# A change to a kernel

A Trainium2 kernel in raw Bass. Each change is traced through the code before it is run; then its result is given, and at the end why.

## The inputs

From the reference program:

~~~python
kernel_name = 'mk_perceiver_d1_seqx_r4_7f30c4'
~~~

The reference program's inputs, by name, type and shape:

~~~text
x: float32 [16, 64, 256]
ctx_1024: float32 [16, 1024, 256]
L0_xattn_cos: float32 [1024, 32]
L0_xattn_sin: float32 [1024, 32]
L0_xattn_ln_lat_g: float32 [256]
L0_xattn_ln_lat_b: float32 [256]
L0_xattn_ln_ctx_g: float32 [256]
L0_xattn_ln_ctx_b: float32 [256]
L0_xattn_Wq: float32 [256, 1024]
L0_xattn_Wkv: float32 [256, 2048]
L0_xattn_Wo: float32 [1024, 256]
L0_xattn_bo: float32 [256]
L0_attn_Wqkv: float32 [768, 256]
L0_attn_bqkv: float32 [768]
L0_attn_Wout: float32 [256, 256]
L0_attn_bout: float32 [256]
L0_attn_proj: float32 [16, 16, 64]
L0_ffn_Wg: float32 [256, 8]
L0_ffn_W1: float32 [8, 256, 1024]
L0_ffn_b1: float32 [8, 1024]
L0_ffn_W2: float32 [8, 1024, 256]
L0_ffn_b2: float32 [8, 256]
~~~

## The kernel

This version passes the check below. Parts that the changes do not touch are left out, as marked.

~~~python
from contextlib import ExitStack
import numpy as np
import concourse.bass as bass
from concourse import mybir
F32 = mybir.dt.float32
F32R = mybir.dt.float32r
U32 = mybir.dt.uint32
I32 = mybir.dt.int32
ALU = mybir.AluOpType
ACT = mybir.ActivationFunctionType
P = 128
B, N, D = 16, 64, 256
S = 1024
H, DH = 16, 64
HALF = DH // 2
INNER = H * DH
KC = D // P
PAIRS = H // 2
ST = S // P
TOK = B * N
TT = TOK // P
STEPS = B * PAIRS
QUADS = STEPS // 4
HT = ST // 2
HALF_S = S // 2
TILES = B * ST
EPS = 1e-5
CLIP = 11.0
SCALE = DH ** -0.5
LOW, HIGH = float(np.exp(-CLIP)), float(np.exp(CLIP))
F = 1024
FT = F // P
E = 8
# ... lines 34 to 40 left out
AH, AD, AM = 16, 16, 64
# ... lines 42 to 44 left out
def build(nc, x, ctx_1024, cos, sin, lat_g, lat_b, ctx_g, ctx_b, Wq, Wkv, Wo, bo, Wqkv, bqkv, Wout, bout, proj,
          Wg, W1, b1, W2, b2, out):
    with ExitStack() as ctx:
        def sem(name):
            return ctx.enter_context(nc.semaphore(name))
        def sb(name, shape, dt=F32, scope=ctx):
            return scope.enter_context(nc.sbuf_tensor(name, shape, dt))
# ... lines 52 to 55 left out
        l_parts = sb("l_parts", [P, 4])
# ... lines 57 to 62 left out
        raw = sb("raw", [P, 2, ST, D])
        fill = sb("fill", [P, D + 2])
        with ExitStack() as turning:
            xt = sb("xt", [P, D // HALF, HT, HALF], F32, turning)
            kr_third = sb("kr_third", [P, S], F32, turning)
        wout_raw = sb("wout_raw", [P, KC, D])
        bo_all = sb("bo_all", [P, D])
# ... lines 70 to 74 left out
        vecs2 = sb("vecs2", [P, E * FT + 4])
# ... lines 76 to 79 left out
        before = sb("before", [P, TT + 1, E])
# ... lines 81 to 83 left out
        xattn = ctx.enter_context(ExitStack())
# ... lines 85 to 87 left out
        ctab = sb("ctab", [P, S], F32, xattn)
        stab = sb("stab", [P, S], F32, xattn)
        with ExitStack() as rounding:
            ct_read = sb("ct_read", [P, 3, 2, KC, HALF_S], F32, rounding)
        ct = sb("ct", [P, 3, 2, KC, HALF_S], F32R, xattn)
        xc = sb("xc", [P, 3, 2, HT, D], F32R, xattn)
        with ExitStack() as first:
# ... lines 95 to 98 left out
            cs_raw = sb("cs_raw", [P, 2, ST, HALF], F32, first)
# ... lines 100 to 106 left out
            sb("between", [P, 1312 + S], F32, first)
# ... lines 108 to 110 left out
        zt = sb("zt", [P, KC, 512], F32, xattn)
        lsum = sb("lsum", [P, 4 * N], F32, xattn)
        o_part = sb("o_part", [P, 4 * N], F32, xattn)
# ... lines 114 to 121 stand in the diff
        xattn.close()
        wqkv_raw = raw[:, 1, 0:6]
        lin = ctx.enter_context(ExitStack())
        with ExitStack() as middle:
# ... lines 126 to 131 left out
        with ExitStack() as middle:
# ... lines 133 to 142 left out
        with ExitStack() as middle:
# ... lines 144 to 193 left out
        l_rows = nc.dram_tensor("l_rows", [2, 2, P], F32, kind="Internal").ap()
        x_turned = nc.dram_tensor("x_turned", [KC, P, HALF_S], F32, kind="Internal").ap()
        acc = out.rearrange("b n d -> (b n) d")
        bank = ctx.enter_context(nc.psum_tensor("bank", [P, 8, 512], F32))
        flat = bank[:].rearrange("p a b -> p (a b)")
# ... lines 199 to 205 stand in the diff
        bias_ld, lsum_ld = sem("bias_ld"), sem("lsum_ld")
        bias_ps, bias_done, wv_done = sem("bias_ps"), sem("bias_done"), sem("wv_done")
        vec2_ld, wout_ld, misc_ld, b2_ld, proj_ld = (sem(n) for n in ("vec2_ld", "wout_ld", "misc_ld", "b2_ld", "proj_ld"))
# ... lines 209 to 230 left out
        vec_done = sem("vec_done")
# ... lines 232 to 236 left out
        crep_done, tab_ps, tab_done = sem("crep_done"), sem("tab_ps"), sem("tab_done")
        q_ps, q_act = sem("q_ps"), sem("q_act")
        stats_done, rstd_done, shift_done, xhat_done = (sem(n) for n in ("stats_done", "rstd_done", "shift_done", "xhat_done"))
        xt_done, xt_moved = sem("xt_done"), sem("xt_moved")
        xT_ps, ctf_done, ct_hi_done, ct_lo_done, x_hi_done, x_lo_done = sem("xT_ps"), sem("ctf_done"), sem("ct_hi_done"), sem("ct_lo_done"), sem("x_hi_done"), sem("x_lo_done")
        k_ps, kw_done, ku_done, kr_done = sem("k_ps"), sem("kw_done"), sem("ku_done"), sem("kr_done")
        sw_ld = [sem(f"sw_ld{i}") for i in range(2)]
        s_ps, exp_done, clamp_done, p_hi_done, p_lo_done = sem("s_ps"), sem("exp_done"), sem("clamp_done"), sem("p_hi_done"), sem("p_lo_done")
        z_ps, zt_done, o_ps, o_half, o_sum, o_done = (
            sem(n) for n in ("z_ps", "zt_done", "o_ps", "o_half", "o_sum", "o_done"))
        part_hi_done, part_lo_done, h_split = sem("part_hi_done"), sem("part_lo_done"), sem("h_split")
        y_ps, y_done, bo_ld, x2_ld, xbo_done = (sem(n) for n in ("y_ps", "y_done", "bo_ld", "x2_ld", "xbo_done"))
        def wait(eng, s, count):
            if count > 0:
                eng.wait_ge(s, count)
        def there(j):
            return 0 <= j < STEPS
        def due(j, first):
            return j >= first and (j - first) % 4 == 0 and (j - first) // 4 < QUADS
        def expert_of(eng, g):
            return eng.value_load(group_expert[0:1, g:g + 1], min_val=0, max_val=E - 1)
        def tile_at(n):
            return n // HT % 3, n % HT
        def tile_cols(whole, t):
            return whole.rearrange("p k (i t s) -> p k i t s", t=HT, s=HALF)[:, :, :, t]
        def by_tile(whole):
            return whole.rearrange("p (t i s) -> p t i s", t=HT, s=HALF)
# ... lines 264 to 266 left out
        def half_written(j):
            if j == 1:
                return 2
            return (j + 9) // 4 if j >= 3 and j % 4 == 3 and (j + 9) // 4 < 2 * B else 0
# ... lines 271 to 277 stand in the diff
            return 2 * (j // PAIRS) + j % 4 // 2
        def pairs_of(j):
            return [j % PAIRS // 4 * 4 + j % 2 * 2 + a for a in range(2)]
        def last_key(h):
            return h // 2 * PAIRS + 5 + h % 2 * 2
        def step_part(whole, j):
            return whole[:, j // 2 % 2, j % 2].rearrange("p t c -> p (t c)")
        def quad_cols(n):
            return n // 2 * N, n % 2 * 4
        def hT(g, f):
            return raw[:, 1, g % 2 * 4 + f // 2, f % 2 * ROWS:(f % 2 + 1) * ROWS]
# ... lines 289 to 296 left out
        def wq_high(n):
            return wq_part(p_hi, n)
        def wq_low(n):
            return wq_part(p_lo, n)
# ... lines 301 to 310 left out
        def _(sp):
# ... lines 312 to 335 left out
            def step(j):
                h = half_written(j)
                if h:
                    sp.wait_ge(xt_done, HT * (h - 1))
                    wait(sp, xt_moved, 80 * (h - 2))
                    for i in range(4):
                        sp.dma_start(x_turned[:, :, i * P:(i + 1) * P].rearrange("c (k p) s -> p (c k) s", p=HALF),
                                     xt[i * HALF:(i + 1) * HALF].rearrange("p k t s -> p k (t s)")).then_inc(xt_moved, 16)
                if due(j, 6):
                    n = (j - 6) // 4
# ... lines 346 to 373 stand in the diff
                sp.dma_start(wv[P - 1:P, KC - 1, i * 512:(i + 1) * 512], bias_rows[HALF * i:HALF * i + 1, :]).then_inc(bias_ld, 16)
            for j in range(STEPS + 5):
                step(j)
# ... lines 377 to 382 left out
                if j in (STEPS - 14, STEPS - 12):
                    i = (j - STEPS + 14) // 2
                    half = slice(i * TT // 2, (i + 1) * TT // 2)
                    sp.wait_ge(x_lo_done, TILES - 2 * ST + (i + 1) * HT)
                    sp.wait_ge(xt_done, TILES - 3 * ST + (i + 1) * HT)
                    sp.dma_start(raw[:, 0, half], x.rearrange("b n d -> (b n) d").rearrange("(t p) d -> p t d", p=P)[:, half]).then_inc(x2_ld, 16)
# ... lines 389 to 393 left out
                if j in (STEPS - 5, STEPS - 4):
                    half = slice((j - STEPS + 5) * PAIRS // 2, (j - STEPS + 6) * PAIRS // 2)
                    sp.wait_ge(z_ps, STEPS - PAIRS)
# ... lines 397 to 452 left out
        def _(pool):
# ... lines 454 to 464 left out
            for c in range(2):
# ... lines 466 to 468 left out
                pool.tensor_tensor(xl_vpe[:, t], xl_mom[:, t, 1], eps, ALU.add).then_inc(xl_var, 1)
                pool.wait_ge(xl_var, 3 * c + 1)
                pool.tensor_tensor(xl_sum[:, t], xl_vpe[:, t], eps, ALU.mult).then_inc(xl_var, 1)
                pool.wait_ge(xl_var, 3 * c + 2)
                pool.tensor_tensor(xl_vpe[:, t], xl_sum[:, t], xl_mom[:, t, 1], ALU.add).then_inc(xl_var, 1)
# ... lines 474 to 476 left out
                pool.tensor_tensor(xl_sum[:, t], xl_mom[:, t, 0], xl_rsd[:, t], ALU.mult).then_inc(xl_nmr_done, 1)
                pool.wait_ge(xl_nmr_done, 2 * c + 1)
                pool.tensor_scalar(xl_nmr[:, t], xl_sum[:, t], -1.0, None, ALU.mult).then_inc(xl_nmr_done, 1)
            def step(j):
                if there(j + 2):
# ... lines 482 to 488 stand in the diff
                    i = n % 2
                    pool.wait_ge(stats_done, 2 * (n + 1))
                    if n >= ST + 2:
                        pool.wait_ge(xhat_done, n - 1)
                    pool.tensor_tensor(ve[:, i:i + 1], mv[:, i, 1:2], consts[:, 3:4], ALU.add).then_inc(rstd_done, 1)
                    pool.wait_ge(rstd_done, 2 * n + 1)
                    pool.tensor_tensor(rstd[:, i:i + 1], ve[:, i:i + 1], consts[:, 2:3], ALU.pow).then_inc(rstd_done, 1)
                if there(j + 4):
                    n, t = tile_at(j + 4)
                    pool.wait_ge(x_hi_done, j + 5)
                    pool.tensor_tensor(xc[:, n, 1, t, 0:D - 1], raw[:, (j + 4) // ST % 2, (j + 4) % ST, 0:D - 1], xc[:, n, 0, t, 0:D - 1].bitcast(F32),
                                       ALU.subtract).then_inc(x_lo_done, 1)
# ... lines 501 to 509 left out
            for c in range(2):
# ... lines 511 to 513 left out
                pool.tensor_tensor(xl_vpe[:, t], xl_mom[:, t, 1], consts[:, 3:4].to_broadcast([P, ST // 2]), ALU.add).then_inc(rstd_done, ST // 2)
                pool.wait_ge(rstd_done, (2 * c + 1) * ST // 2)
                pool.tensor_tensor(xl_rsd[:, t], xl_vpe[:, t], consts[:, 2:3].to_broadcast([P, ST // 2]), ALU.pow).then_inc(rstd_done, ST // 2)
            constants()
# ... lines 518 to 524 stand in the diff
                        at = b * (AD + 1) + AD
                        pool.memset(vbd[b * N:(b + 1) * N, :, :, at:at + 1], 1.0).then_inc(vbd_ones, 1)
                        pool.wait_ge(vbd_ones, b + 2)
            def moment_scale(c, t):
                pool.wait_ge(l_stats[c], t + 1)
                pool.tensor_tensor(vpe[:, c, t:t + 1], mom[:, c, t, 1:2], cvec[:, 1:2], ALU.add).then_inc(l_var[c], 1)
                pool.wait_ge(l_var[c], t + 1)
                pool.tensor_tensor(rsd[:, c, t:t + 1], vpe[:, c, t:t + 1], cvec[:, 0:1], ALU.pow).then_inc(l_rstd[c], 1)
            def output_bias(t):
# ... lines 534 to 536 left out
                pool.tensor_tensor(raw[:, 0, t], raw[:, 0, t], bout_all[:], ALU.add).then_inc(x1b_done, 1)
# ... lines 538 to 573 left out
        def _(act):
# ... lines 575 to 592 left out
            def sum_out(n, c):
                act.wait_ge(z_ps, 4 * n + 3 + c)
                wait(act, o_ps, n)
                if n == 0:
                    act.wait_ge(wv_done, 2)
                if c == KC - 1:
                    wait(act, lsum_ld, 64 * n - 48)
                act.copy(zt[:, c], psZ[c]).then_inc(zt_done, 1)
            def normalised(j):
                for n in stats_at(j - 1):
                    i = n % 2
                    x_ = raw[:, n // ST % 2, n % ST]
                    act.wait_ge(shift_done, n + 1 - ST)
                    if n == ST:
                        act.wait_ge(xhat_done, ST)
                    act.activation(x_, x_, ACT.Identity, bias=shift[:, i:i + 1], scale=rstd[:, i:i + 1]).then_inc(xhat_done, 1)
            def rows_high(j):
                if there(j + 4):
                    n, t = tile_at(j + 4)
                    act.wait_ge(xhat_done, j + 5)
                    if t == 0 and j + 4 >= 3 * HT:
                        h = (j + 4) // HT - 3
                        act.wait_ge(z_ps, h // 2 * PAIRS + h % 2 * 2 + 6)
                    act.copy(xc[:, n, 0, t, 0:D - 1], raw[:, (j + 4) // ST % 2, (j + 4) % ST, 0:D - 1]).then_inc(x_hi_done, 1)
            def context_high(t):
                n, at = tile_at(t)
                low = tile_cols(low_as_read(n), at)
                act.wait_ge(xT_ps, t + 1)
                for k in range(KC):
                    last = act.activation(low[:, k], psT[:, k * P:(k + 1) * P].rearrange("p (i s) -> p i s", s=HALF), ACT.Identity,
                                          bias=vecs[:, 3, k:k + 1], scale=vecs[:, 2, k:k + 1])
                last.then_inc(ctf_done, 1)
                act.wait_ge(ctf_done, t + 1)
                act.copy(tile_cols(ct[:, n, 0], at), low).then_inc(ct_hi_done, 1)
            def half_high(h):
                low = low_as_read(h)
                act.wait_ge(xt_moved, 80 * (h - 1))
                for k in range(KC):
                    last = act.activation(low[:, k], low[:, k], ACT.Identity, bias=vecs[:, 3, k:k + 1], scale=vecs[:, 2, k:k + 1])
# ... lines 632 to 643 stand in the diff
                    n = (j - 8) // 4
                    act.wait_ge(o_ps, n + 1)
# ... lines 646 to 669 stand in the diff
                        act.wait_ge(xT_ps, j + 3)
                    else:
# ... lines 672 to 674 left out
                    act.dma_start(raw[:, b % 2, tiles], ctx_1024[b].rearrange("(p t) d -> p t d", t=ST)[:, tiles]).then_inc(ctx_ld[i], 16)
                if there(j) and j % 4 == 0:
# ... lines 677 to 679 left out
                if j in (STEPS - 10, STEPS - 9):
                    r = j - STEPS + 10
                    act.wait_ge(xt_moved, 80 * (2 * B - 3) + 64)
                    for h in range(2):
                        act.dma_start(wout_raw[:, r, h * P:(h + 1) * P].rearrange("p (g d) -> p g d", d=AD),
                                      Wout[r * P:(r + 1) * P, :].rearrange("p (g h d) -> p h g d", h=2, d=AD)[:, h]).then_inc(wout_ld, 16)
# ... lines 686 to 702 stand in the diff
                act.copy(w[:, :, c * P:(c + 1) * P], bank[:, n % 2, 0:D].rearrange("p (k c) -> p k c", k=KC)).then_inc(lw_done, 1)
            def queries(g, c):
                act.wait_ge(q_ps, PAIRS * c + g + 1)
                act.copy(qo[:, g, c * 512:(c + 1) * 512], q_bank(g, c)).then_inc(q_act, 1)
            def latents_high(u):
                act.wait_ge(latT_done, TT // 2 + u + 1)
                act.copy(lat_part(0, u), latT[:, :, (TT // 2 + u) * P:(TT // 2 + u + 1) * P]).then_inc(part_hi_done, 1)
            def latents_normalised(t):
                act.wait_ge(xl_nmr_done, 2 * (t // (TT // 2)) + 2)
                act.activation(xl[:, t], xl[:, t], ACT.Identity, bias=xl_nmr[:, t:t + 1], scale=xl_rsd[:, t:t + 1]).then_inc(xl_norm_act, 1)
            latents_normalised(2)
            latents_normalised(3)
            act.wait_ge(vec_done, 1)
            for t in range(TT // 2):
                lat_turned(t)
            act.copy(bcol[:], vecs[:, 3].unsqueeze(2).to_broadcast([P, KC, HALF])).then_inc(vec_done, 1)
# ... lines 719 to 721 left out
            for n in range(PAIRS // 2):
                act.copy(wq_high(n), wq_raw[:, :, n * 2 * P:(n + 1) * 2 * P]).then_inc(part_hi_done, 1)
            key_weights(0)
            key_weights(1)
            for g in range(7):
                queries(g, 0)
                if g < TT // 2:
                    lat_turned(TT // 2 + g)
# ... lines 730 to 760 stand in the diff
                act.wait_ge(qk_ps, t + 1)
                for r in range(4):
                    last = act.activation(qkT[:, t % 2, r], bank[:, 7, r * P:(r + 1) * P], ACT.Identity, bias=vecs2[:, E * FT + r:E * FT + r + 1])
                last.then_inc(qk_done, 1)
            def features(t):
                act.wait_ge(f_ps, t + 1)
                for x_, to in enumerate((feat_q, feat_k)):
                    act.activation(to[:, t % 2], bank[:, 0:4, x_ * 2 * P:(x_ + 1) * 2 * P].rearrange("p r (b c) -> p r b c", b=2), ACT.Relu).then_inc(f_done, 1)
            def attention_turned(t):
# ... lines 770 to 772 left out
                act.copy(attT[:, t % 2].rearrange("p b c -> p (b c)"), bank[:, 5, 0:D]).then_inc(attT_done, 1)
            def input_turned(t):
                act.wait_ge(xfT_ps, t + 1)
                act.copy(xfT[:, t % 2], bank[:, 5, D:2 * D]).then_inc(xfT_done, 1)
            def gap_turned(t):
                act.wait_ge(gap_done, t + 1)
                act.activation(gate[:, 1, t:t + 1], gate[:, 0, t:t + 1], ACT.Exp).then_inc(gap_exp, 1)
            def second_rows(t):
                act.wait_ge(xn_done[1], t + 1)
                act.copy(xn_all[:, 1, t, 0:D], xn_all[:, 0, t, 0:D]).then_inc(second_done, 1)
# ... lines 783 to 841 left out
        def _(dve):
# ... lines 843 to 874 left out
            def shifts(j):
                for n in stats_at(j - 1):
                    i = n % 2
                    dve.wait_ge(rstd_done, 2 * (n + 1))
                    if n >= ST + 2:
                        dve.wait_ge(xhat_done, n - 1)
                    dve.scalar_tensor_tensor(out=shift[:, i:i + 1], in0=mv[:, i, 0:1], scalar=-1.0, in1=rstd[:, i:i + 1],
                                             op0=ALU.mult, op1=ALU.mult).then_inc(shift_done, 1)
            def counted(j):
                for n in stats_at(j):
                    b, t = n // ST, n % ST
                    if t % 2 == 0:
                        dve.wait_ge(ctx_ld[t // 2], 16 * (b + 1))
                    dve.bn_stats(bst[:, n % 2], raw[:, b % 2, t]).then_inc(stats_done, 1)
                    dve.wait_ge(stats_done, 2 * n + 1)
                    dve.bn_aggr(mv[:, n % 2], bst[:, n % 2]).then_inc(stats_done, 1)
            def blocks_turned(j):
                for n in stats_at(j - 2):
                    dve.wait_ge(xhat_done, n + 1)
                    if n % HT == 0:
                        wait(dve, xt_moved, 80 * (n // HT - 3) + 64)
                    dve.transpose(xt[:, :, n % HT], raw[:, n // ST % 2, n % ST].rearrange("p (k s) -> p k s", s=HALF)).then_inc(xt_done, 1)
# ... lines 897 to 903 stand in the diff
            def added(n):
                dve.wait_ge(o_half, n + 1)
                dve.tensor_tensor(o_part[:], out_bank(n, 0), o_part[:], ALU.add).then_inc(o_sum, 1)
            def divided(n):
                at, g = quad_cols(n)
                dve.wait_ge(o_sum, 2 * n + 2)
                dve.wait_ge(lsum_ld, 64 * n + 64)
                dve.tensor_tensor(qo[:, g:g + 4, at:at + N], o_part[:].rearrange("p (g n) -> p g n", n=N),
                                  lsum[:].rearrange("p (g n) -> p g n", n=N), ALU.mult).then_inc(o_done, 1)
# ... lines 913 to 931 stand in the diff
                dve.tensor_tensor(tile_cols(ct[:, n, 1], at), tile_cols(low_as_read(n), at), tile_cols(ct[:, n, 0], at).bitcast(F32), ALU.subtract).then_inc(ct_lo_done, 1)
            def half_low(h):
# ... lines 934 to 962 stand in the diff
                if t % HT == 0:
                    dve.wait_ge(xl_nmr_done, 2 * (t // HT) + 2)
                dve.bn_stats(xl_st6[:, t], raw[:, 0, t]).then_inc(stats_done, 1)
                dve.wait_ge(stats_done, 2 * t + 1)
                dve.bn_aggr(xl_mom[:, t], xl_st6[:, t]).then_inc(stats_done, 1)
            def query_weights_low(n):
                dve.wait_ge(part_hi_done, n + 1)
                dve.tensor_tensor(wq_low(n), wq_raw[:, :, n * 2 * P:(n + 1) * 2 * P], wq_high(n).bitcast(F32), ALU.subtract).then_inc(part_lo_done, 1)
            def latents_low(u):
                dve.wait_ge(part_hi_done, PAIRS // 2 + u + 1)
                dve.tensor_tensor(lat_part(1, u), latT[:, :, (TT // 2 + u) * P:(TT // 2 + u + 1) * P], lat_part(0, u).bitcast(F32),
                                  ALU.subtract).then_inc(part_lo_done, 1)
            for n in range(ST):
                dve.wait_ge(rstd_done, (n // HT + 1) * ST)
# ... lines 977 to 991 stand in the diff
            def moments(c, t):
                dve.bn_stats(st6[:, c, t], raw[:, 0, t]).then_inc(l_bn[c], 1)
                dve.wait_ge(l_bn[c], t + 1)
                dve.bn_aggr(mom[:, c, t], st6[:, c, t]).then_inc(l_stats[c], 1)
            def normalise(c, t):
# ... lines 997 to 1000 left out
                to = xn_all[:, 0, t, 0:D] if c else xn[:, t % 2]
                dve.tensor_scalar(to, raw[:, 0, t], mom[:, c, t, 0:1], rsd[:, c, t:t + 1], ALU.subtract, ALU.mult).then_inc(xn_done[c], 1)
            def projected(t):
                dve.wait_ge(y_ps, t + 1)
                dve.tensor_tensor(raw[:, 0, t], y_bank(t), raw[:, 0, t], ALU.add).then_inc(y_done, 1)
# ... lines 1006 to 1066 left out
            def slots(t):
                gates(t)
                dve.wait_ge(rank_ps, t + 1)
                dve.tensor_tensor(of_slot[:, t], bank[:, 7, 0:E], slot_0[:], ALU.add).then_inc(slot_step, 1)
                dve.wait_ge(slot_step, 3 * t + 1)
                dve.tensor_tensor(slot_of[:, t], pick[:, :, t], of_slot[:, t].unsqueeze(1).to_broadcast([P, TOPK, E]), ALU.mult).then_inc(slot_step, 1)
                dve.wait_ge(slot_step, 3 * t + 2)
                dve.tensor_reduce(slot_f[:, :, t], slot_of[:, t], mybir.AxisListType.X, ALU.add).then_inc(slot_step, 1)
                dve.wait_ge(slot_step, 3 * t + 3)
                dve.tensor_copy(slot[:, :, t], slot_f[:, :, t]).then_inc(slot_done, 1)
            def constants():
# ... lines 1078 to 1085 left out
                dve.tensor_scalar(slot_0[:], iota[:, 0:E], float(TOK), -1.0, ALU.mult, ALU.add)
                dve.tensor_scalar(group_steps[:], iota[:, 0:TOK // ROWS], float(ROWS), None, ALU.mult)
                dve.tensor_scalar(group_full[:], iota[:, 0:TOK // ROWS], float(ROWS), float(ROWS), ALU.mult, ALU.add)
# ... lines 1089 to 1113 stand in the diff
            normalise(0, 0)
            divided(QUADS - 2)
            inverted(QUADS - 1)
# ... lines 1117 to 1120 left out
            def group_experts(rows_of, thresholds, op, first, n, done, early=None):
# ... lines 1122 to 1126 left out
                dve.tensor_reduce(n_exp[:, 0], n_over[:], mybir.AxisListType.X, ALU.add).then_inc(count_done, 1)
                dve.wait_ge(count_done, done + 2)
                if early is not None:
                    dve.tensor_tensor(n_exp[:, 0], n_exp[:, 0], early, ALU.add).then_inc(count_done, 1)
                    done += 1
                    dve.wait_ge(count_done, done + 2)
                dve.tensor_tensor(n_upto[:], n_exp[:, 0].unsqueeze(1).to_broadcast([P, E, E]), upto[:], ALU.mult).then_inc(count_done, 1)
                dve.wait_ge(count_done, done + 3)
                dve.tensor_reduce(n_exp[:, 1], n_upto[:], mybir.AxisListType.X, ALU.add).then_inc(count_done, 1)
# ... lines 1136 to 1284 left out
        def _(pe):
# ... lines 1286 to 1306 left out
            def scores(j):
                if there(j):
# ... lines 1309 to 1312 left out
                    for t in range(HT):
                        for a, g in enumerate(pairs_of(j)):
                            for c in range(2):
                                cols = slice(a * 512 + t * P + c * N, a * 512 + t * P + (c + 1) * N)
# ... lines 1317 to 1321 left out
            def keys(j):
                if there(j):
                    h = half_of(j)
                    for a, g in enumerate(pairs_of(j)):
                        w = slice(g * P, (g + 1) * P)
                        wait(pe, ku_done, 2 * (j - 1) + a + 1)
                        if a == 0:
                            pe.wait_ge(ct_lo_done, HT * (h + 1))
                        parts = [(l, r, k) for k in range(KC) for l, r in ((wk_hi, 0), (wk_hi, 1), (wk_lo, 0))]
                        for m, (l, r, k) in enumerate(parts):
                            last = pe.matmul(psK[:, a * 512:(a + 1) * 512], l[:, k, w], ct[:, h % 3, r, k], start=(m == 0), stop=(m == len(parts) - 1))
                        last.then_inc(k_ps, 1)
# ... lines 1334 to 1340 left out
            def sums(j):
                if there(j):
                    h, c = j // 2, j % 2
                    n, f, i = h // 2, h % 2, h % 2
                    slot_ = (h // 4 * 2 + f) % 3
                    cols = slice(c * P, (c + 1) * P)
                    pe.wait_ge(p_lo_done, 2 * h + 2)
                    pe.wait_ge(x_lo_done, HT * (h // 4 * 2 + f + 1))
                    if f == 0:
                        wait(pe, zt_done, 2 * (n - 1) + c + 1)
                    if j == 0:
                        pe.wait_ge(consts_done, 1)
                    if j <= 1:
                        pe.wait_ge(q_act, 2 * PAIRS - 1 + j)
                    if slot_ == 2:
                        pe.wait_ge(consts_done, 2)
                    parts = [(t, l, r) for t in range(HT) for l, r in ((0, p_hi), (1, p_hi), (0, p_lo))]
                    for m, (t, l, r) in enumerate(parts):
                        last = pe.matmul(psZ[c], xc[:, slot_, l, t, cols], r[:, i, :, t], start=(f == 0 and m == 0), stop=(f == 1 and m == len(parts) - 1),
                                         skip_group_check=True)
                    last.then_inc(z_ps, 1)
            def outputs(n):
# ... lines 1363 to 1369 stand in the diff
                    pe.wait_ge(xnT_done, 1)
                if n == 0:
# ... lines 1372 to 1383 left out
            def two_steps(j):
                if due(j, 8):
# ... lines 1386 to 1396 stand in the diff
                    pe.wait_ge(latT_done, (c + 1) * TT // 2)
                    if c == 0:
# ... lines 1399 to 1415 left out
            def biases():
                pe.wait_ge(wv_ld, 16)
                pe.wait_ge(vec_done, 2)
                pe.wait_ge(latT_done, TT // 2)
                for k in range(KC):
                    for c in range(2):
                        last = pe.matmul(bank[c * HALF:(c + 1) * HALF, 4, :], bcol[:, k], wv[:, k, c * 512:(c + 1) * 512], start=(k == 0), stop=(k == KC - 1))
# ... lines 1423 to 1436 left out
            keys(0)
            keys(1)
            turn_context(7)
            queries(7, 0)
            queries(0, 1)
# ... lines 1442 to 1457 stand in the diff
                if n == 0:
                    pe.wait_ge(wout_ld, 64)
                if n == 1:
                    pe.wait_ge(vec_done, 3)
                if n >= 2:
                    pe.wait_ge(lw_done, n - 1)
                if n in (2, 5):
                    pe.wait_ge(wqkv_ld[n // 5], 16)
                for k in range(KC):
                    w, c = (wout_raw, n) if n < 2 else (wqkv_raw, n - 2)
                    last = pe.transpose(bank[:, n % 2, k * P:(k + 1) * P], w[:, c, k * P:(k + 1) * P], ident[:])
                last.then_inc(lw_ps, 1)
            def project_heads(t, first, end):
                if first == 0 and t == 0:
                    pe.wait_ge(ku_done, 2 * STEPS)
# ... lines 1473 to 1490 left out
            for j in range(2, STEPS - 4, 2):
                two_steps(j)
            outputs(QUADS - 3)
# ... lines 1494 to 1519 stand in the diff
            turn(0)
            sums(STEPS - 1)
# ... lines 1522 to 1556 left out
            def products(t):
                pe.wait_ge(f_done, 2 * (t + 1))
                for g in range(APAIRS):
                    for b in range(2):
                        for h in range(2):
                            rows, cols = slice(h * AM, (h + 1) * AM), slice(b * N, (b + 1) * N)
# ... lines 1563 to 1750 left out
~~~

## The check

Each version is built for the chip and then run in the instruction-level simulator with its race detector on. The run must end, and the outputs must be finite and agree with the reference within bounds. A version can fail by a data race, a semaphore race, a deadlock, NaN or inf, wrong values, a read of memory that it has not written, or a refusal by the build. The simulator fills memory that was never written with NaN and refuses most reads of bytes that still belong to an earlier tile.

## Change 1, to the kernel above

~~~diff
--- before.py
+++ after.py
@@ -114,8 +114,10 @@
         kw = sb("kw", [P, 2, S], F32, xattn)
         kr = sb("kr", [P, 2, S], F32, xattn)
         ksw = sb("ksw", [P, 2, S], F32, xattn)
-        pr = sb("pr", [P, S], F32, xattn)
+        kr_fourth = sb("kr_fourth", [P, S], F32, xattn)
         p_hi = sb("p_hi", [P, 2, 2, HT, D], F32R, xattn)
+        with ExitStack() as rounding:
+            pr = sb("pr", [P, 2, 2, HT, D], F32, rounding)
         p_lo = sb("p_lo", [P, 2, 2, HT, D], F32R, xattn)
         xl = raw[:, 1]
         qo = sb("qo", [P, PAIRS, TOK], F32, xattn)
@@ -199,7 +201,6 @@
         psK, psS = flat[:, 0:1024], flat[:, 1024:2048]
         psZ, psT = (bank[:, 6], bank[:, 7]), bank[:, 5]
         heads = (bank[:, 2:4], bank[:, 4:6])
-        pr_by_head = pr[:].rearrange("p (t h c) -> p h t c", h=2, c=P)
         wq_ld, wk_ld, wv_ld, wo_ld, cs_ld, vec_ld, w_last_ld = (sem(n) for n in ("wq_ld", "wk_ld", "wv_ld", "wo_ld", "cs_ld", "vec_ld", "w_last_ld"))
         x_ld = [sem(f"x_ld{i}") for i in range(2)]
         ctx_ld = [sem(f"ctx_ld{i}") for i in range(4)]
@@ -271,7 +272,7 @@
         def low_as_read(h):
             return ct_read[:, h % 3, 1]
         def kr_at(j):
-            return kr_third[:] if j % 3 == 2 else kr[:, j % 3]
+            return (kr_third[:], kr[:, 0], kr[:, 1], kr_fourth[:])[j % 4]
         def out_bank(n, r):
             return bank[:, r, 0:4 * N] if n < QUADS - 2 else (bank[:, 5, D:D + 4 * N], bank[:, 3, 0:4 * N])[r]
         def half_of(j):
@@ -346,28 +347,29 @@
                     sp.wait_ge(zt_done, 2 * n + 2)
                     wait(sp, lsum_ld, 64 * n)
                     sp.dma_start(l_parts[:], zt[P - 1:P, KC - 1].rearrange("o (p e) -> o p e", e=4)).then_inc(lsum_ld, 16)
+                if there(j + 4):
+                    i = j % 2
+                    sp.wait_ge(kw_done, 2 * (j + 5))
+                    wait(sp, kr_done, j + 3)
+                    for r in range(4):
+                        to, of = r * HALF, (r ^ 1) * HALF
+                        sp.dma_start(ksw[to:to + HALF, i], kw[of:of + HALF, i]).then_inc(sw_ld[i], 16)
+                if due(j, 7):
+                    n = (j - 7) // 4
+                    sp.wait_ge(o_sum, 2 * n + 1)
+                    sp.dma_start(l_rows.rearrange("q h (p e) -> (q h p) e", e=4), l_parts[:]).then_inc(lsum_ld, 16)
+                if h:
+                    sp.wait_ge(xt_moved, 80 * (h - 2) + 64)
+                    if h >= 3:
+                        sp.wait_ge(k_ps, 2 * last_key(h - 3) + 2)
+                    sp.dma_start(low_as_read(h), x_turned.rearrange("c p s -> p c s")).then_inc(xt_moved, 16)
                 if due(j, 8):
                     n = (j - 8) // 4
                     sp.wait_ge(lsum_ld, 64 * n + 32)
                     wait(sp, o_done, n)
                     for h_ in range(2):
                         sp.dma_start(lsum[h_ * DH:(h_ + 1) * DH, :].rearrange("p (q c) -> p q c", q=2), l_rows[:, h_].partition_broadcast(DH)).then_inc(lsum_ld, 16)
-                if there(j + 3):
-                    i = (j + 3) % 2
-                    sp.wait_ge(kw_done, 2 * (j + 4))
-                    for r in range(4):
-                        to, of = r * HALF, (r ^ 1) * HALF
-                        sp.dma_start(ksw[to:to + HALF, i], kw[of:of + HALF, i]).then_inc(sw_ld[i], 16)
-                if h:
-                    sp.wait_ge(xt_moved, 80 * (h - 2) + 64)
-                    if h >= 3:
-                        sp.wait_ge(k_ps, 2 * last_key(h - 3) + 2)
-                    sp.dma_start(low_as_read(h), x_turned.rearrange("c p s -> p c s")).then_inc(xt_moved, 16)
-                if due(j, 7):
-                    n = (j - 7) // 4
-                    sp.wait_ge(o_sum, 2 * n + 1)
-                    sp.dma_start(l_rows.rearrange("q h (p e) -> (q h p) e", e=4), l_parts[:]).then_inc(lsum_ld, 16)
-            for j in range(-3, 0):
+            for j in range(-4, 0):
                 step(j)
             sp.wait_ge(bias_done, 1)
             for i in range(2):
@@ -482,7 +484,10 @@
                     i = j % 2
                     pool.wait_ge(ku_done, 2 * (j + 3))
                     if j >= 0:
-                        pool.wait_ge(clamp_done, j + 1)
+                        if there(j + 4):
+                            pool.wait_ge(k_ps, 2 * (j + 4) + 1)
+                        else:
+                            pool.wait_ge(clamp_done, j + 1)
                     pool.wait_ge(sw_ld[i], ((j + 2) // 2 + 1) * 64)
                     pool.tensor_tensor(kr_at(j + 2), kr_at(j + 2), ksw[:, i], ALU.add).then_inc(kr_done, 1)
                 for n in stats_at(j):
@@ -518,7 +523,7 @@
             for j in range(-5, STEPS):
                 step(j)
                 if j == STEPS - 2:
-                    pool.wait_ge(s_ps, STEPS - 2)
+                    pool.wait_ge(s_ps, STEPS - 3)
                     pool.memset(vbd[:], 0.0).then_inc(vbd_ones, 1)
                     pool.wait_ge(vbd_ones, 1)
                     for b in range(2):
@@ -632,12 +637,21 @@
                 last.then_inc(ctf_done, 1)
                 act.wait_ge(ctf_done, ST + h - 1)
                 act.copy(ct[:, h % 3, 0], low).then_inc(ct_hi_done, HT)
-            def step(j):
+            def opening(j):
                 if 0 <= j + 9 < ST:
                     context_high(j + 9)
-                if j < 0:
-                    rows_high(j)
-                    normalised(j)
+                rows_high(j)
+                normalised(j)
+                loads(j)
+            def exponential(j):
+                act.wait_ge(s_ps, j + 1)
+                wait(act, z_ps, j // 2 * 2 - 2)
+                act.activation(step_part(pr, j).rearrange("p (t h c) -> p h t c", h=2, c=P), heads[j % 2].rearrange("p h (t c) -> p h t c", c=P),
+                               ACT.Exp, scale=SCALE).then_inc(exp_done, 1)
+            def weights_high(j):
+                act.wait_ge(clamp_done, j + 1)
+                act.copy(step_part(p_hi, j), step_part(pr, j)).then_inc(p_hi_done, 1)
+            def even_step(j):
                 if due(j, 6):
                     sum_out((j - 6) // 4, 1)
                 if due(j, 8):
@@ -646,24 +660,38 @@
                     wait(act, o_done, n)
                     act.copy(o_part[:], out_bank(n, 1)).then_inc(o_half, 1)
                 if j == STEPS - 2:
+                    weights_turned(3)
+                    weights_turned(4)
+                if there(j):
+                    exponential(j)
+                    exponential(j + 1)
+                    weights_high(j)
+                normalised(j)
+                rows_high(j)
+                if half_written(j - 1):
+                    half_high(half_written(j - 1))
+                loads(j)
+                if j == STEPS - 4:
+                    act.wait_ge(tab_ps, 4)
+                    act.copy(vecs2[:], bank[:, 1, 0:E * FT + 4]).then_inc(vec_done, 1)
+                    weights_turned(0)
+                if j == STEPS - 2:
+                    weights_turned(5)
+                    weights_turned(6)
+            def odd_step(j):
+                if there(j):
+                    weights_high(j)
+                if due(j, 5):
+                    sum_out((j - 5) // 4, 0)
+                normalised(j)
+                rows_high(j)
+                loads(j)
+                if j == STEPS - 3:
                     weights_turned(1)
                     weights_turned(2)
-                if there(j):
-                    act.wait_ge(s_ps, j + 1)
-                    wait(act, p_lo_done, j)
-                    act.activation(pr_by_head, heads[j % 2].rearrange("p h (t c) -> p h t c", c=P), ACT.Exp, scale=SCALE).then_inc(exp_done, 1)
-                if due(j, 5):
-                    sum_out((j - 5) // 4, 0)
-                if j >= 0:
-                    normalised(j)
-                if there(j):
-                    act.wait_ge(clamp_done, j + 1)
-                    wait(act, z_ps, j // 2 * 2 - 2)
-                    act.copy(step_part(p_hi, j), pr[:]).then_inc(p_hi_done, 1)
-                if j >= 0:
-                    rows_high(j)
-                if half_written(j - 1):
-                    half_high(half_written(j - 1))
+                if j == STEPS - 1:
+                    weights_turned(7)
+            def loads(j):
                 if j >= -1 and j % 2 == 1 and (j + 1) // PAIRS + 2 < B:
                     b, i = (j + 1) // PAIRS + 2, (j + 1) % PAIRS // 2
                     if j + 1 < ST:
@@ -686,17 +714,6 @@
                 if j == STEPS - 8:
                     act.dma_start(bo_all[:], bo.partition_broadcast(P)).then_inc(bo_ld, 16)
                     act.dma_start(bout_all[:], bout.partition_broadcast(P)).then_inc(bo_ld, 16)
-                if j == STEPS - 3:
-                    act.wait_ge(tab_ps, 4)
-                    act.copy(vecs2[:], bank[:, 1, 0:E * FT + 4]).then_inc(vec_done, 1)
-                    weights_turned(0)
-                if j == STEPS - 2:
-                    weights_turned(3)
-                    weights_turned(4)
-                if j == STEPS - 1:
-                    weights_turned(5)
-                    weights_turned(6)
-                    weights_turned(7)
             def weights_turned(n):
                 act.wait_ge(lw_ps, n + 1)
                 w, c = (woutT, n) if n < 2 else (wqkvT, n - 2)
@@ -730,31 +747,32 @@
                 if g == 5:
                     biases()
                 if g >= 1:
-                    step(g - 10)
+                    opening(g - 10)
                 if 0 <= g - 3:
                     latents_high(g - 3)
-            step(-3)
+            opening(-3)
             act.wait_ge(w_last_ld, 32)
             act.activation(w_last[:], w_last[:], ACT.Identity, scale=g_last[:]).then_inc(bias_done, 1)
-            step(-2)
+            opening(-2)
             queries(7, 0)
             queries(0, 1)
-            step(-1)
+            opening(-1)
             queries(1, 1)
             queries(2, 1)
             queries(3, 1)
-            step(0)
+            even_step(0)
             queries(4, 1)
             queries(5, 1)
-            step(1)
+            odd_step(1)
             queries(6, 1)
             queries(7, 1)
             def turned(t):
                 act.wait_ge(xnT_ps, t + 1)
                 act.copy(xnT[:, t % 2].rearrange("p k c -> p (k c)"), bank[:, 5, 0:D]).then_inc(xnT_done, 1)
-            for j in range(2, STEPS + 5):
-                step(j)
-                if j == STEPS + 1:
+            for j in range(2, STEPS + 6, 2):
+                even_step(j)
+                odd_step(j + 1)
+                if j == STEPS:
                     turned(0)
             act.wait_ge(vec_done, 3)
             def keys_queries(t):
@@ -897,7 +915,7 @@
             def clamped(j):
                 if there(j):
                     dve.wait_ge(exp_done, j + 1)
-                    dve.tensor_scalar(pr[:], pr[:], LOW, HIGH, ALU.max, ALU.min).then_inc(clamp_done, 1)
+                    dve.tensor_scalar(step_part(pr, j), step_part(pr, j), LOW, HIGH, ALU.max, ALU.min).then_inc(clamp_done, 1)
             def inverted(n):
                 dve.wait_ge(lsum_ld, 64 * n + 16)
                 dve.reciprocal(l_parts[:], l_parts[:]).then_inc(o_sum, 1)
@@ -913,19 +931,19 @@
             def weights_low(j):
                 if there(j):
                     dve.wait_ge(p_hi_done, j + 1)
-                    wait(dve, z_ps, j // 2 * 2 - 2)
-                    dve.tensor_tensor(step_part(p_lo, j), pr[:], step_part(p_hi, j).bitcast(F32), ALU.subtract).then_inc(p_lo_done, 1)
+                    dve.tensor_tensor(step_part(p_lo, j), step_part(pr, j), step_part(p_hi, j).bitcast(F32), ALU.subtract).then_inc(p_lo_done, 1)
             def keys_turned(j, a):
-                if there(j + 3):
-                    i, f = (j + 3) % 2, (j + 3) % 4 // 2
+                if there(j + 4):
+                    i, f = j % 2, j % 4 // 2
                     cols, places = slice(a * 512, (a + 1) * 512), slice(f * HALF_S, (f + 1) * HALF_S)
-                    dve.wait_ge(k_ps, 2 * (j + 3) + a + 1)
+                    dve.wait_ge(k_ps, 2 * (j + 4) + a + 1)
                     if a == 0:
-                        wait(dve, kr_done, j + 2)
+                        if j >= -2:
+                            dve.wait_ge(sw_ld[i], 64 * ((j + 2) // 2 + 1))
                         wait(dve, s_ps, j + 1)
                     keys_ = psK[:, cols].rearrange("p (i t s) -> p t i s", t=HT, s=HALF)
                     dve.tensor_tensor(by_tile(kw[:, i, cols]), keys_, by_tile(stab[:, places]), ALU.mult).then_inc(kw_done, 1)
-                    dve.tensor_tensor(by_tile(kr_at(j + 3)[:, cols]), keys_, by_tile(ctab[:, places]), ALU.mult).then_inc(ku_done, 1)
+                    dve.tensor_tensor(by_tile(kr_at(j)[:, cols]), keys_, by_tile(ctab[:, places]), ALU.mult).then_inc(ku_done, 1)
             def context_low(t):
                 n, at = tile_at(t)
                 dve.wait_ge(ct_hi_done, t + 1)
@@ -934,29 +952,39 @@
                 dve.wait_ge(ct_hi_done, HT * (h + 1))
                 dve.tensor_tensor(ct[:, h % 3, 1], low_as_read(h), ct[:, h % 3, 0].bitcast(F32), ALU.subtract).then_inc(ct_lo_done, HT)
             def opening(j):
+                if 0 <= j + 9 < ST:
+                    context_low(j + 9)
+                if j <= -4:
+                    shifts(j)
                 keys_turned(j, 0)
                 keys_turned(j, 1)
-                shifts(j)
+                if j > -4:
+                    shifts(j)
                 counted(j)
-                if 0 <= j + 9 < ST:
-                    context_low(j + 9)
                 blocks_turned(j)
-            def step(j):
+            def two_steps(j):
                 if due(j, 8):
                     added((j - 8) // 4)
-                if due(j, 7):
-                    inverted((j - 7) // 4)
                 shifts(j)
                 counted(j)
                 clamped(j)
                 keys_turned(j, 0)
                 keys_turned(j, 1)
+                clamped(j + 1)
                 weights_low(j)
                 blocks_turned(j)
                 if due(j, 10):
                     divided((j - 10) // 4)
-                if half_written(j - 2):
-                    half_low(half_written(j - 2))
+                if due(j + 1, 7):
+                    inverted((j - 6) // 4)
+                shifts(j + 1)
+                counted(j + 1)
+                keys_turned(j + 1, 0)
+                keys_turned(j + 1, 1)
+                weights_low(j + 1)
+                blocks_turned(j + 1)
+                if half_written(j - 1):
+                    half_low(half_written(j - 1))
             for t in range(ST):
                 if t % 2 == 0:
                     dve.wait_ge(ctx_ld[t // 2], 16)
@@ -977,15 +1005,17 @@
                 dve.tensor_scalar(raw[:, 0, n], raw[:, 0, n], xl_mom[:, n, 0:1], xl_rsd[:, n:n + 1], ALU.subtract, ALU.mult).then_inc(xhat_done, 1)
             key_weights(0)
             key_weights(1)
-            for j in range(-9, -3):
+            for j in range(-9, -4):
                 opening(j)
-                if -7 <= j <= -4:
+                if j >= -7:
                     latents_low(j + 7)
+            latents_low(3)
             query_weights_low(0)
             dve.wait_ge(tab_done, 2)
+            opening(-4)
             opening(-3)
+            query_weights_low(1)
             opening(-2)
-            query_weights_low(1)
             opening(-1)
             query_weights_low(2)
             query_weights_low(3)
@@ -1089,25 +1119,24 @@
                 for k in range(TOPK):
                     dve.scalar_tensor_tensor(out=xn_all[:, k, :, D], in0=iota[:, 0:TT], scalar=float(P), in1=numbers[:].to_broadcast([P, TT]),
                                              op0=ALU.mult, op1=ALU.add)
-            for j in range(STEPS):
-                step(j)
+            for j in range(0, STEPS, 2):
+                two_steps(j)
                 if j == 2:
                     dve.wait_ge(q_ps, 2 * PAIRS)
                     for part in range(2):
                         last = dve.memset(xc[:, 2, part, :, D - 1:D].bitcast(F32), 1.0 - part)
                     last.then_inc(consts_done, 1)
-                if j == 3:
                     dve.wait_ge(bias_ps, 1)
                     dve.wait_ge(bias_done, 2)
                     value_weights(0)
                     value_weights(1)
-                if STEPS - 6 <= j < STEPS:
-                    t = j - STEPS + 6
-                    if t == 0:
+                if j >= STEPS - 6:
+                    if j == STEPS - 6:
                         dve.wait_ge(bo_ld, 32)
                         dve.wait_ge(x2_ld, 32)
-                    for u in (t, t + 6) if t < 2 else (t,):
-                        dve.tensor_tensor(raw[:, 0, u], raw[:, 0, u], bo_all[:], ALU.add).then_inc(xbo_done, 1)
+                    i = (j - STEPS + 6) // 2
+                    for t in range(3 * i, min(3 * i + 3, TT)):
+                        dve.tensor_tensor(raw[:, 0, t], raw[:, 0, t], bo_all[:], ALU.add).then_inc(xbo_done, 1)
             dve.wait_ge(xbo_done, TT)
             projected(0)
             added(QUADS - 2)
@@ -1363,7 +1392,7 @@
                 pe.wait_ge(zt_done, 2 * n + 2)
                 wait(pe, o_sum, 2 * n)
                 if n < QUADS - 2:
-                    pe.wait_ge(ku_done, 8 * n + 22)
+                    pe.wait_ge(ku_done, 8 * n + 24)
                 else:
                     pe.wait_ge(exp_done, STEPS)
                 if n == QUADS - 1:
@@ -1386,11 +1415,11 @@
                     outputs((j - 8) // 4)
                 scores(j)
                 scores(j + 1)
-                if due(j, 8) and there(j + 3):
+                if due(j, 8):
                     pe.wait_ge(o_sum, (j - 8) // 2 + 2)
-                keys(j + 3)
+                keys(j + 4)
                 sums(j - 2)
-                keys(j + 4)
+                keys(j + 5)
                 sums(j - 1)
             def queries(g, c):
                 if g == 0:
@@ -1442,16 +1471,17 @@
             keys(2)
             queries(1, 1)
             queries(2, 1)
+            keys(3)
             queries(3, 1)
             pe.wait_ge(q_act, PAIRS + 2)
             scores(0)
             pe.wait_ge(ctf_done, ST)
             pe.wait_ge(bias_done, 1)
             scores(1)
-            keys(3)
+            keys(4)
             queries(4, 1)
             queries(5, 1)
-            keys(4)
+            keys(5)
             queries(6, 1)
             queries(7, 1)
             def weights_turned(n):
@@ -1494,26 +1524,24 @@
             scores(STEPS - 4)
             scores(STEPS - 3)
             pe.wait_ge(o_sum, 2 * QUADS - 4)
-            keys(STEPS - 1)
-            sums(STEPS - 6)
-            pe.wait_ge(ku_done, 2 * STEPS)
             pe.wait_ge(vec2_ld, 32)
             pe.transpose(bank[:, 1, 0:E * FT + 4], vec_rows2[:], ident[0:E * FT + 4, 0:E * FT + 4]).then_inc(tab_ps, 1)
             weights_turned(0)
-            sums(STEPS - 5)
+            sums(STEPS - 6)
             weights_turned(1)
             weights_turned(2)
+            sums(STEPS - 5)
+            weights_turned(3)
+            weights_turned(4)
             scores(STEPS - 2)
             scores(STEPS - 1)
-            weights_turned(3)
-            weights_turned(4)
-            sums(STEPS - 4)
             weights_turned(5)
             weights_turned(6)
-            sums(STEPS - 3)
+            sums(STEPS - 4)
             weights_turned(7)
             pe.wait_ge(lw_done, 7)
             project_heads(0, 0, PAIRS)
+            sums(STEPS - 3)
             outputs(QUADS - 2)
             sums(STEPS - 2)
             pe.wait_ge(o_sum, 2 * QUADS - 2)
~~~

### Trace

1. The hunks in order.
 - Allocation: `pr` [P,S] is dropped. `kr_fourth` [P,S] is new, and a new `pr` [P,2,2,HT,D] F32 in a scope that closes before `p_lo`, so `pr` and `p_lo` share bytes.
 - `pr_by_head` is dropped; `kr_at` becomes four slots by `j % 4`.
 - SP: the swap DMA moves from j+3 to j+4, with a new wait on `kr_done`; order is changed; the loop starts at -4.
 - Pool: the wait before `kr_done` becomes `k_ps >= 2(j+4)+1` where that step exists; the `vbd` memset waits for `s_ps >= STEPS-3`.
 - ACT: `opening`, `even_step`, `odd_step`, `loads`; two exponentials come before the first copy.
 - DVE: `clamped`, `weights_low`, `keys_turned` at j+4; `two_steps`; the tail additions are regrouped.
 - PE: `outputs` waits `8n+24`; keys shift by one; the tail is reordered.

2. Space. P*S is 4 KiB per partition; old `pr` is 4 KiB, replaced by `kr_fourth` of 4 KiB. New `pr` is 2*2*4*256*4 = 16 KiB, and `p_lo` has the same shape and 4-byte type, so it lies on the same bytes. Net growth is zero. `wq_part(p_hi, n)` uses `p_hi`; its size is unchanged.

3. Aliasing of `pr` with `p_lo`. `step_part(whole, j)` picks `whole[:, j//2%2, j%2]`, 4 slots of 4 KiB. Exp of step j writes slot j%4, clamp works in place, ACT copies to `p_hi`, DVE subtracts in place into `p_lo`. PE then reads `p_lo` in `sums`. Is exp(j+4) ordered after those reads? Exp waits `z_ps >= j//2*2-2`. `sums(s)` has h = s//2 and reads half i = h%2 for both steps 2h, 2h+1. For j=4 the wait is 2: sums 0 and 1, both reading h=0. This closes it. For j=5 the same value 2. The `p_hi` copy follows exp on the same queue after that wait. The elementwise in-place subtract has equal addresses and 4-byte elements, so the overlap is exact.

4. Early use of these bytes. `wq_part(p_lo, n)` can also live there; `wq_part(p_lo)` is read by PE in `queries` until `queries(7,1)`. Exp(0) is issued in `even_step(0)` before ACT's `queries(4,1)`, hence before PE finished reading query weights in slots of `p_lo`. Does exp(0) into `pr` slot 0 hit weights still needed? In the old code exp wrote separate `pr`, and only the `p_hi` copy and the `p_lo` subtract of step 0 wrote there, with `p_hi` copy also issued before `queries(4,1)` on ACT. `wq_part`'s body is left out; its slot for part n (n = 0..3, 2 pairs of P columns each: KC*2*P = 512 columns, 2 KiB) would be four parts of 2 KiB = 8 KiB, within 16 KiB. New writes are exp(0) and exp(1) at `even_step(0)`, slots 0 and 1. Exp(1) now precedes `queries(4,1)` where before, `p_hi` slot 1 was written at step(1), after `queries(5,1)`.

5. Test of that. Does PE issue `queries(4,1)` before or after `scores(1)`? PE order: queries(3,1), scores(0), scores(1), keys(4), queries(4,1), queries(5,1), keys(5), queries(6,1), queries(7,1). Exp(1) waits only `s_ps >= 2`, so it runs while queries(4..7,1) are pending. In the old kernel `weights_low(0)` wrote `p_lo` slot 0 and `p_hi` slot 0 under the same conditions, so slot 0 holds no live weights for g = 4..7. Slot 1 was written in the old kernel after ACT had copied queries(5,1), `q_ps` 14, so only groups 6 and 7 were then unread. Where weights of groups 4 and 5 (n=2) sit relative to slot 1 is decided by `wq_part`, left out. Four 2 KiB parts in the far half of the array, slots 2 and 3, fit both facts; slots 2 and 3 are written by exp(2) and exp(3), which come after ACT's `queries(7,1)`, q_ps 16, so all weights are read. The old slot 0 write before groups 4..7 suggests the placement is in the second half.

6. `lat_part(0/1, u)` placement is also left out; it is split latents, KC*P per u, two tiers. It is read by the same second-half queries, so it must already avoid slots written at step 0. No printed line puts it in slot 1.

7. `kr_at` four slots: j%4 = 0 `kr_third`, 1 `kr[:,0]`, 2 `kr[:,1]`, 3 `kr_fourth`. `kr_third` lies in `turning`'s region, after `xt`; `wout_raw` starts at the scope's base, so it and `bo_all` overlap `xt`. `xt` is 8*4*32*4 bytes = 4 KiB per partition; `wout_raw` is 2 KiB, `bo_all` 1 KiB and the left-out lines follow. Old use of `kr_third`: j%3==2, last j = 125 (STEPS=128). New: last j = 124. Its writes by `keys_turned(120)`, and reads by scores(124). Later tensors over `kr_third` are unlike before in timing only by being read one step earlier, which relaxes them.

8. `keys_turned(j)` writes step j+4 into slot j%4, after `s_ps >= j+1`, that is after scores(j) read that slot. Its `kw[:, i]`, i=j%2, was last read by the swap DMA of step j+2; wait `sw_ld[i] >= 64*((j+2)//2+1)`. j=-2: 64, step 0's swap. j=0: 128, step 2's swap. Closed. The `ctab`/`stab` source and half f = j%4//2 match (j+4)%4//2.

9. Swap DMA at SP j: `kw_done >= 2(j+5)`, and `kr_done >= j+3` so that Pool finished step j+2 reading `ksw[i]`. Shared `sw_ld[i]` increments: the next set on one parity waits `kr_done`, which waited on the previous full count. Closed. Pool at j waits `sw_ld[i] >= ((j+2)//2+1)*64`, j=0: 128. Closed.

10. Pool's replaced wait. `clamp_done >= j+1` becomes `k_ps >= 2(j+4)+1`. Pool writes `kr_at(j+2)` after `ku_done 2(j+3)`; the wait must serve pacing. Cycle test: PE `keys(j+4)` waits `ku_done >= 2(j+3)+a+1`, so k_ps of j+4 needs step j+3 turned, which needs `s_ps >= j` and `sw_ld` for step j+1, so `kr_done` j+2 at most via the SP wait. For even j PE order is scores(j), scores(j+1), keys(j+4). scores(j+1) needs kr_done j+2, and Pool step j makes kr_done j+3. Closed. For odd j, keys(j+4) is keys((j-1)+5), before the next scores(j+1), which needs kr_done j+2. Closed; it also waits on sums(j-3), needing p_lo_done of j-2. Closed.

11. DVE against ACT and PE. Two-steps(j): clamped(j) needs exp(j); keys_turned(j) needs keys(j+4), after scores(j+1); then clamped(j+1) and weights_low(j). ACT even: exponential(j), (j+1), weights_high(j), which needs clamp(j). scores(j+1) writes heads[(j+1)%2] after exp(j-1). No cycle. PE keys(j+4) writes `psK` bank set 0-1 after `o_sum` for outputs; outputs(n) at j=4n+8 waits `ku_done >= 8n+24` = 2(j+4): steps through j+3 turned, all old psK uses. DVE does keys_turned(j-1) in the preceding pair, closed. `added` at j needs `o_half`: ACT even_step(j) copies it first, after sum_out(n,1). ACT's `z_ps 4n+4`: sums 4n+3 = j-5, issued in pair j-4. Closed.

12. inverted: `due(j+1,7)` at j=4n+6 needs `lsum_ld 64n+16`, from SP at j=4n+6 after `zt_done 2n+2`. sum_out(n,1) is in even_step(4n+6), before exponential. z_ps 4n+4 comes from sums(4n+3), PE pair 4n+4. SP's swap at 4n+6 follows its l_parts load; next `due(j,7)` needs o_sum 2n+1, produced after DVE keys_turned(j) of pair 4n+6, which needs keys(4n+10). Swap at 4n+7 precedes the l_rows store and waits kw_done 2(4n+12), made in keys_turned(4n+7), after inverted. Closed. `divided` at 4n+10 needs lsum_ld 64n+64, from SP at 4n+8 after its swap with kw_done 2(4n+13), turned at DVE 4n+8. Closed.

13. half writes: h at odd j=4m+3; SP at that j then waits `k_ps` of last_key(h-3). h=(j+9)//4; j=3, h=3, last_key(0)=5: keys(5) done before. j=7: h=4, last_key(1)=7. j=11: h=5, last_key 13; keys(13) is PE pair 8. Closed. `half_high` at ACT even j+1, `half_low` at DVE pair j+1. `ct[h%3]` first used: h=3 serves key 12 or 10 (half_of(10)=3): keys(10) in PE pair 6; half_low(3) at pair 4. Closed. xt writes by blocks_turned wait xt_moved as before.

14. Tail on PE: weights_turned(n) write bank n%2, that is banks 0-1, psK. The removed `ku_done >= 2*STEPS` guarded the `bank[:,1]` transpose against DVE's read of psK for key step 127. Keys(127) is now issued in pair 122 (keys(j+5)); `outputs(QUADS-3)`, issued before the tail, waits `ku_done >= 8n+24` with n = 29, which is 2*STEPS; further waits are `o_sum >= 2*QUADS-4`, and scores(125), needing kr_done 126. o_sum 60: `added(QUADS-3)` at j=124, plus inverted: n pairs of counts to n=29, i.e. after `added(29)` at j=8+116=124, first in two_steps(124). keys_turned(123), step 127, precedes it in pair 122 on DVE's queue, and DVE completes in strict FIFO. ku_done of 127 is thereby also ordered through the same engine's later semaphore. Closed by that `ku_done` wait, and by `added` too, provided the detector takes same-engine completion order.

15. Banks 2-5: exp(125) and exp(126) pacing unchanged. ACT tail: tab copy and weights_turned(0) at even_step(124); (1),(2) at odd 125; (3),(4) before exp(126); (5),(6) at the end of even 126; (7) at odd 127. PE: weights_turned(2) waits lw_done 1, (4) waits 3, (6) waits 5, (7) waits 6. sums(122) needs p_lo 124, closed; sums(123) likewise. PE `weights_turned(3)` waits lw_done 2: ACT (1) in odd_step(125), after weights_high(125) and sum_out. odd 125: due(125,5) gives n=30, z_ps 123 = sums(122), which PE issues before. Closed. sums(124) needs p_lo 126. ACT even_step(126): sum_out(30,1) needs z_ps 124, issued. Closed. zt wait in sums(124): n=31, zt_done 2*30+1, closed. vec_done order of the tab copy is kept.

16. Pool `vbd` wait `s_ps >= 125` at j=126: Pool must add kr 128 slots? The memset follows step(126), which skips there(128). `kr_done` 128 is already issued at j=125. `vbd` bytes are left out; with the `kr` slot changes, scores(124) being the last reader of its aliased bytes would suit `kr_third`, slot 0, count 125. This agrees exactly.

17. Forecast. The counts agree everywhere on the printed lines. The riskiest new access is exp writing `pr` over `p_lo`, closed by `z_ps, j // 2 * 2 - 2` moved to the exponential; the remaining doubt is the unseen placement in `wq_part` and `lat_part` for slot 1.

Verdict before the run: it passes the check (chance of passing: 70 in 100).

### Result

The version deadlocked.

~~~text
DeadlockException: Deadlock detected!
simulate(): machine quiescent with 10 timeline(s) still parked — deadlock:
  Core 0: DVE waits for ACT, ACT waits for DVE.
  Core 0: DVE is stuck at I-7184 (TensorTensor, kernel.py:1001): part_hi_done (Sem248) is 7 and must be >= 8. ACT I-3973 (TensorCopy, kernel.py:726) would add 1, but comes 2 instructions after I-3970, where ACT is stuck; 20 more instructions would add to it.
  Core 0: ACT is stuck at I-3970 (EventSemaphore, just before kernel.py:613): shift_done (Sem221) is 0 and must be >= 1. DVE I-7191 (TensorScalarPtr, kernel.py:899) would add 1, but comes 4 instructions after I-7184, where DVE is stuck; 119 more instructions would add to it.
  Core 0: PL is stuck at I-2233 (TensorTensor, kernel.py:498): stats_done (Sem219) is 18 and must be >= 20. DVE I-7198 (BNStats, kernel.py:906) would add 1, but comes 9 instructions after I-7184, where DVE is stuck; 237 more instructions would add to it.
  Core 0: PE is stuck at I-11866 (EventSemaphore, just before kernel.py:1361): ku_done (Sem233) is 0 and must be >= 1. DVE I-7194 (TensorTensor, kernel.py:946) would add 1, but comes 6 instructions after I-7184, where DVE is stuck; 255 more instructions
~~~

## Trying a fix

DVE stands in `latents_low(3)`: `part_hi_done` is 7 and `PAIRS // 2 + 3 + 1` is 8. ACT adds the eighth in `latents_high(3)`, at `g == 6`, after `opening(-4)`, whose `normalised(-4)` waits for `shift_done >= 1`. That count comes from DVE's `shifts(-4)`, inside `opening(-4)`. The change put `latents_low(3)` before `opening(-4)`, closing a cycle. Pool (`stats_done` 18, needs 20) and PE (`ku_done` 0, needs 1, in `keys(1)`; its entry is cut) are behind DVE. The repair tried here supplies `shifts(-4)` before `latents_low(3)`. Moving the whole opening forward would also put the first `kw` and `kr_third` writes and the `ctab` and `stab` reads before the `tab_done` wait, so only its context and shift parts move.

~~~diff
--- before.py
+++ after.py
@@ -1010,8 +1010,13 @@
                 if j >= -7:
                     latents_low(j + 7)
+            context_low(5)
+            shifts(-4)
             latents_low(3)
             query_weights_low(0)
             dve.wait_ge(tab_done, 2)
-            opening(-4)
+            keys_turned(-4, 0)
+            keys_turned(-4, 1)
+            counted(-4)
+            blocks_turned(-4)
             opening(-3)
             query_weights_low(1)
~~~

`shifts(-4)` needs `rstd_done` 18, which Pool gives after `stats_done` 18. ACT then passes `normalised(-4)` and reaches `latents_high(3)`. DVE then turns step 0, for which PE has already issued `keys(0)`, and frees `keys(1)`. Every call of the opening still occurs once, so no count changes. `keys(2)` and `keys(3)` find their openings consistent, likely also with the left-out `q_bank` waits. The doubt is a race hidden so far, in the bytes of `pr`, `kr_third` or the tail. Chance of passing: 66 in 100.

The patched version passed the check.

The run confirms that issuing `shifts(-4)` before `latents_low(3)` lets the start-up finish; the patched version was not run on a chip. It cures the cycle and adds no wait. It gives up issuing `latents_low(3)` ahead of every part of that opening, and writes the opening out inline. Placing `latents_low(3)` after the turning of step 0 would likely serve too, untried. The forecast's remark on `q_bank` guessed at left-out lines.

## Why change 1 failed

The rule comes from the code and the message: each engine's own stream stops at an unmet wait, so an increment behind that wait is not given. Before the change `opening(-4)`, with its `shifts(j)`, preceded `latents_low(3)` on DVE, which protected the same ACT order. The Trainium skill's debugging-hangs page names an unsatisfiable set of semaphore waits as a cause of hangs, so a chip would hang too (not run).

The trace in hindsight. No step visited the prologue hunk on DVE. Step 1's DVE entry leaves out the moved `latents_low(3)` and the loop now ending before -4, and its ACT entry does not set the repeated `opening(g - 10)` beside `latents_high(g - 3)`.

Steps 10 and 11 tested for cycles only in the steady state and in selected pairs. Step 11's "No cycle" holds for the pair it traced, not for the start. Step 17's "The counts agree everywhere on the printed lines" assumed that the openings paired up as before. The totals did, but the order in which they are given did not, and no step tested it.

Step 13 also names key 12 for half 3, but `half_of(12)` is 2; its conclusion rests on key 10 and stands. Step 5 has the old `weights_low(0)` write slot 0 of both `p_lo` and `p_hi`. It writes only `p_lo`; ACT's copy in the old `step(0)` writes `p_hi`. This has no part in the deadlock.

Running ACT's loop for `g` = 6 beside DVE's printed start-up calls would have shown the cycle. Steps 4 to 6 spent the prologue's attention on `wq_part` and `lat_part` placement instead.

To carry over. When a change moves a call that waits ahead of other calls on its engine, lay that engine's calls beside those of the engine that gives the awaited increment, at the start-up as well as in the steady state. Check that this increment does not stand behind a wait that only something issued after the moved call can meet, directly or through a third engine.
